# A change to a kernel

A Trainium2 kernel in Tile for eight cores. Each change is traced through the code before it is run; then its result is given, and at the end why.

## The inputs

From the reference program:

~~~python
kernel_name = 'mk_prb_d1_jaxref_r8_249ffe'
~~~

The reference program's inputs, by name, type and shape, before any split over the cores:

~~~text
L0_attn_u: bfloat16 [2, 2048, 128]
L0_attn_in_proj_w: bfloat16 [642, 128]
L0_attn_conv_w: bfloat16 [384, 1, 4]
L0_attn_conv_b: bfloat16 [384]
L0_attn_dt_bias: bfloat16 [2]
L0_attn_A_log: bfloat16 [2]
L0_attn_D_param: bfloat16 [2]
L0_attn_norm_w: bfloat16 [256]
L0_attn_out_proj_w: bfloat16 [128, 256]
L0_ffn_gate_w: bfloat16 [8, 128]
L0_ffn_w1: bfloat16 [8, 341, 128]
L0_ffn_w2: bfloat16 [8, 341, 128]
L0_ffn_w3: bfloat16 [8, 128, 341]
~~~

## The kernel

This version passes the check below.

~~~python
import contextlib
import numpy as np
import concourse.bass as bass
from concourse import mybir
BF = mybir.dt.bfloat16
F32 = mybir.dt.float32
ACT = mybir.ActivationFunctionType
ALU = mybir.AluOpType
ALL = ("core_a", "core_b", "hbm")
GROUPS = [list(range(8))]
M3 = (113, 113, 115)
BUFS = {"m": 2, "h1": 2, "h2": 2, "acc0": 1, "acc1": 1}
def input_shard_spec():
    return {
        "L0_ffn_w1": (ALL, None, None),
        "L0_ffn_w2": (ALL, None, None),
        "L0_ffn_w3": (ALL, None, None),
    }
def core_table():
    t = np.zeros((8, 128, 8), np.float32)
    for r in range(8):
        j = r % 4
        t[r, :, 0] = 1.0 if j > 0 else 0.0
        t[r, :, 1] = 1.0 if j > 0 else 0.0
        t[r, :, 2] = 1.0 if j > 1 else 0.0
        t[r, :, 3] = 1.0 if j > 2 else 0.0
        t[r, :, 4] = 1.0 - t[r, :, 2]
        t[r, :, 5] = 1.0 - t[r, :, 3]
    return t
def kernel(tc, ins, outs):
    nc = tc.nc
    pe, dve, act, pool, sp = nc.tensor, nc.vector, nc.scalar, nc.gpsimd, nc.sync
    u = ins["L0_attn_u"].rearrange("b l d -> (b l) d")
    ins = {k: (v[tuple(slice(None) for _ in v.shape)]) for k, v in ins.items()}
    win = ins["L0_attn_in_proj_w"]
    pid = nc.partition_id()
    table = nc.inline_tensor(core_table(), name="core_table")
    AP = bass.AP
    with (
        tc.sbuf_pool(name="sb", bufs=1) as sb,
        tc.sbuf_pool(name="rot", bufs=3) as rot,
        tc.psum_pool(name="ps", bufs=1) as ps,
        contextlib.ExitStack() as stack,
    ):
        walls = [sb.tile([128, 8, 2 * m + 128], BF, name=f"wall{j}") for j, m in enumerate(M3)]
        sall = sb.tile([128, 8, 130], BF, name="sall")
        bigs = [sb.tile([128, 8, 256], BF, name=f"big{h}") for h in range(2)]
        cc = stack.enter_context(tc.collective(replica_groups=GROUPS, shared_outs=[t[:] for t in (*walls, sall, *bigs)], sems=6))
        ET = mybir.EngineType
        stack.enter_context(tc.manual_schedule(engines={ET.Activation, ET.Pool, ET.PE, ET.DVE}))
        incs = []
        def send(k, dst, src):
            incs.append(cc.remote_dma_broadcast_einops(dst[:], src, remote_sem=cc.sems[k], repeat="R p f -> S p R f"))
        def arrived(k, dst):
            cc.wait_inc(cc.sems[k], incs[k], acquire=[dst[:]])
        def bank(name, tag="m"):
            return ps.tile([128, 512], F32, name=name, tag=tag, bufs=BUFS[tag])
        def bankb(name, tag="m"):
            return ps.tile([128, 1024], BF, name=name, tag=tag, bufs=BUFS[tag])
        def bcast_row(ap1d, n):
            return ap1d.unsqueeze(0).broadcast_to([128, n])
        alog = sb.tile([128, 2], BF, name="alog")
        act.dma_start(out=alog[:], in_=bcast_row(ins["L0_attn_A_log"], 2))
        wx = sb.tile([128, 3, 128], BF, name="wx")
        act.dma_start(out=wx[:], in_=win[256:640, :].rearrange("(p j) c -> p j c", j=3))
        cw = sb.tile([128, 3, 4], BF, name="cw")
        act.dma_start(out=cw[:], in_=ins["L0_attn_conv_w"].rearrange("(p j) o k -> p j (o k)", j=3))
        us = sb.tile([128, 5, 128], BF, name="us")
        pool.memset(us[:, 4, :], 0.0)
        onesb = sb.tile([128, 512], BF, name="onesb")
        dve.memset(onesb[:], 1.0)
        sp.dma_start(out=us[:, 0:4, :].rearrange("p (h j) c -> p h (j c)", h=2), in_=u[bass.ds(pid * 512, 512), :].rearrange("(h p j) c -> p h (j c)", h=2, j=2))
        sp.dma_start(out=us[0:3, 4, :], in_=u[bass.ds(((pid + 7) % 8) * 512 + 509, 3), :])
        tab = sb.tile([128, 8], F32, name="tab")
        sp.dma_start(out=tab[:], in_=table[bass.ds(pid, 1), :, :].rearrange("o p k -> p (o k)"))
        dg = sb.tile([10, 128], BF, name="dg")
        pool.dma_start(out=dg[0:2, :], in_=win[640:642, :])
        pool.dma_start(out=dg[2:10, :], in_=ins["L0_ffn_gate_w"][:, :])
        wz = sb.tile([128, 2, 128], BF, name="wz")
        w1n = sb.tile([115, 3, 128], BF, name="w1n")
        w2n = sb.tile([115, 3, 128], BF, name="w2n")
        w3n = sb.tile([128, 341], BF, name="w3n")
        for dst, src in ((w1n, ins["L0_ffn_w1"]), (w2n, ins["L0_ffn_w2"])):
            win3 = AP(tensor=src.tensor, offset=src.offset, ap=[[128, 115], [113 * 128, 3], [1, 128]])
            sp.dma_start(out=dst[:], in_=win3)
        sp.dma_start(out=w3n[:], in_=ins["L0_ffn_w3"][0, :, :])
        dtb = sb.tile([128, 2], BF, name="dtb")
        dve.memset(dtb[:], 0.0)
        sp.dma_start(out=dtb[0:1, :], in_=ins["L0_attn_dt_bias"].unsqueeze(0))
        cbr = sb.tile([128, 384], BF, name="cbr")
        dve.memset(cbr[:], 0.0)
        sp.dma_start(out=cbr[0:1, :], in_=ins["L0_attn_conv_b"].unsqueeze(0))
        sp.dma_start(out=wz[:], in_=win[0:256, :].rearrange("(p j) c -> p j c", j=2))
        dpar = sb.tile([128, 2], BF, name="dpar")
        sp.dma_start(out=dpar[:], in_=bcast_row(ins["L0_attn_D_param"], 2))
        cbc = sb.tile([128, 1], BF, name="cbc")
        for h in range(2):
            sp.dma_start(out=cbc[h * 64:(h + 1) * 64, :], in_=ins["L0_attn_conv_b"][320:384].unsqueeze(1))
        wo = sb.tile([128, 256], BF, name="wo")
        sp.dma_start(out=wo[:], in_=ins["L0_attn_out_proj_w"][:, :])
        nw = sb.tile([128, 2], BF, name="nw")
        sp.dma_start(out=nw[:], in_=ins["L0_attn_norm_w"].rearrange("(h p) -> p h", p=128))
        onesf = sb.tile([128, 128], F32, name="onesf")
        dve.memset(onesf[:], 1.0)
        epst = sb.tile([128, 1], F32, name="epst")
        dve.memset(epst[:], 1e-5)
        identb = sb.tile([128, 128], BF, name="identb")
        pool.affine_select(out=identb[:], in_=onesb[:, 0:128], pattern=[[1, 128]], compare_op=ALU.is_equal, fill=0.0, base=0, channel_multiplier=-1)
        wk = sb.tile([128, 3, 4, 128], BF, name="wk")
        def scale_taps(eng, j):
            eng.tensor_tensor(out=wk[:, j], in0=wx[:, j, :].unsqueeze(1).broadcast_to([128, 4, 128]), in1=cw[:, j, :].unsqueeze(2).broadcast_to([128, 4, 128]), op=ALU.mult)
        for j in range(3):
            scale_taps(pool, j)
        identf = sb.tile([128, 128], F32, name="identf")
        pool.affine_select(out=identf[:], in_=onesf[:], pattern=[[1, 128]], compare_op=ALU.is_equal, fill=0.0, base=0, channel_multiplier=-1)
        upf = sb.tile([128, 128], F32, name="upf")
        pool.affine_select(out=upf[:], in_=onesf[:], pattern=[[1, 128]], compare_op=ALU.is_ge, fill=0.0, base=0, channel_multiplier=-1)
        wss = [sb.tile([128, 2 * m + 128], BF, name=f"ws{j}") for j, m in enumerate(M3)]
        for j, m in enumerate(M3):
            pool.memset(wss[j][96:128, 2 * m:2 * m + 128], 0.0)
        iota = sb.tile([128, 8], F32, name="iota")
        pool.iota(iota[:], pattern=[[1, 8]], base=0, channel_multiplier=0, allow_small_or_imprecise_dtypes=True)
        def warmup(n):
            warm = bank("warm", "acc0")
            for _ in range(n):
                pe.matmul(warm[:], lhsT=onesb[:, 0:128], rhs=onesb[:], start=True, stop=True)
        warmup(7)
        aneg = sb.tile([128, 2], F32, name="aneg")
        act.activation(out=aneg[:], in_=alog[:], func=ACT.Exp)
        st6 = sb.tile([128, 5, 6], F32, name="st6")
        mv = sb.tile([128, 5, 2], F32, name="mv")
        for i in range(5):
            dve.bn_stats(st6[:, i, :], us[:, i, :])
        for i in range(5):
            dve.bn_aggr(mv[:, i, :], st6[:, i, :])
        rstd = sb.tile([128, 5], F32, name="rstd")
        act.activation(out=rstd[:], in_=mv[:, :, 1], func=ACT.Sqrt, bias=epst[:])
        ptu = bankb("ptu")
        for i in range(4):
            pe.transpose(ptu[:, i * 128:(i + 1) * 128], us[:, i, :], identb[:])
        ptd = bankb("ptd", "acc1")
        pe.transpose(ptd[:, 0:10], dg[:, :], identb[0:10, 0:10])
        dgT = sb.tile([128, 10], BF, name="dgT")
        act.copy(dgT[:], ptd[:, 0:10])
        uT = sb.tile([128, 512], BF, name="uT")
        act.copy(uT[:], ptu[:, 0:512])
        pg = bank("pg", "acc1")
        pgv = pg[:, 0:32].rearrange("p (i e) -> p i e", i=4)
        for i in range(4):
            pe.matmul(pgv[:, i, :], lhsT=uT[:, i * 128:(i + 1) * 128], rhs=dgT[:, 2:10], start=True, stop=True)
        pe.matmul(pg[:, 32:40], lhsT=onesb[:, 0:128], rhs=dgT[:, 2:10], start=True, stop=True)
        dve.tensor_scalar(out=aneg[:], in0=aneg[:], scalar1=-1.0, scalar2=None, op0=ALU.mult)
        unused = sb.tile([128, 1], F32, name="unused")
        act.activation(out=unused[:], in_=epst[:], func=ACT.Softplus)
        dve.reciprocal(out=rstd[:], in_=rstd[:])
        dve.tensor_tensor(out=rstd[:, 4:5], in0=rstd[:, 4:5], in1=tab[:, 0:1], op=ALU.mult)
        xn = sb.tile([128, 5, 128], BF, name="xn")
        for i in (4, 0, 1, 2, 3):
            dve.tensor_scalar(out=xn[:, i, :], in0=us[:, i, :], scalar1=mv[:, i, 0:1], scalar2=rstd[:, i:i + 1], op0=ALU.subtract, op1=ALU.mult)
        gs = sb.tile([128, 8], F32, name="gs")
        dve.tensor_copy(gs[:], pg[:, 32:40])
        lg = sb.tile([128, 4, 8], F32, name="lg")
        dve.tensor_tensor(out=lg[:], in0=gs[:].unsqueeze(1).broadcast_to([128, 4, 8]), in1=mv[:, 0:4, 0].unsqueeze(2).broadcast_to([128, 4, 8]), op=ALU.mult)
        dve.tensor_tensor(out=lg[:], in0=pgv, in1=lg[:], op=ALU.subtract)
        dve.tensor_tensor(out=lg[:], in0=lg[:], in1=rstd[:, 0:4].unsqueeze(2).broadcast_to([128, 4, 8]), op=ALU.mult)
        warmup(3)
        ptfs = []
        def expert_T(j):
            m = M3[j]
            pt = ps.tile([128, 384], BF, name=f"ptf{j}", tag="h2" if j else "m", bufs=2)
            pe.transpose(pt[:, 0:m], w1n[0:m, j, :], identb[0:m, 0:m])
            pe.transpose(pt[:, 128:128 + m], w2n[0:m, j, :], identb[0:m, 0:m])
            pe.transpose(pt[0:m, 256:384], w3n[:, j * 113:j * 113 + m], identb[:])
            src = pt[:, 0:256].rearrange("p (a b) -> p a b", a=2)[:, :, 0:m]
            act.copy(wss[j][:, 0:2 * m].rearrange("p (a b) -> p a b", a=2), src)
            act.copy(wss[j][0:m, 2 * m:2 * m + 128], pt[0:m, 256:384])
            send(j, walls[j], wss[j][:])
        expert_T(0)
        warmup(2)
        wT = sb.tile([128, 4, 384], BF, name="wT")
        for hf in range(2):
            pt = bankb("ptw", "h1")
            for kk in range(2):
                for j in range(3):
                    o = kk * 384 + j * 128
                    pe.transpose(pt[:, o:o + 128], wk[:, j, hf * 2 + kk, :], identb[:])
            o = wT[:, hf * 2:hf * 2 + 2, :].rearrange("c k (p j) -> c k j p", j=3)
            i = pt[:, 0:768].rearrange("c (k j p) -> c k j p", k=2, j=3)
            if hf:
                dve.tensor_copy(o, i)
            else:
                act.copy(o, i)
        ptx = bankb("ptx", "acc0")
        pe.transpose(ptx[:, 512:516], xn[0:4, 4, :], identb[0:4, 0:4])
        for i in range(4):
            pe.transpose(ptx[:, i * 128:(i + 1) * 128], xn[:, i, :], identb[:])
        xT = sb.tile([128, 516], BF, name="xT")
        act.copy(xT[:, 1:4], ptx[:, 512:515])
        for h in range(2):
            act.copy(xT[:, 4 + h * 256:260 + h * 256].rearrange("c (p j) -> c j p", j=2), ptx[:, h * 256:(h + 1) * 256].rearrange("c (j p) -> c j p", j=2))
        warmup(2)
        pdt = bank("pdt", "acc1")
        pdv = pdt[:, 0:8].rearrange("p (i h) -> p i h", h=2)
        pe.matmul(pdv, lhsT=onesb[:, 0:128], rhs=dtb[:].unsqueeze(1).broadcast_to([128, 4, 2]), start=True, stop=False, skip_group_check=True)
        for i in range(4):
            pe.matmul(pdv[:, i, :], lhsT=xT[:, 4 + i * 128:132 + i * 128], rhs=dgT[:, 0:2], start=False, stop=True, skip_group_check=True)
        dt = sb.tile([128, 2, 4], F32, name="dt")
        act.activation(out=dt[:], in_=pdv.rearrange("p i h -> p h i"), func=ACT.Softplus)
        dtA = sb.tile([128, 2, 4], F32, name="dtA")
        m8 = sb.tile([128, 4, 8], F32, name="m8")
        for i in range(4):
            dve.max(out=m8[:, i, :], in_=lg[:, i, :])
        ed = sb.tile([128, 4], F32, name="ed")
        dve.tensor_tensor(out=ed[:], in0=m8[:, :, 1], in1=m8[:, :, 0], op=ALU.subtract)
        dve.tensor_tensor(out=dtA[:], in0=dt[:], in1=aneg[:].unsqueeze(2).broadcast_to([128, 2, 4]), op=ALU.mult)
        pxs = {}
        def conv_xb(i):
            px = pxs[i] = bank("px", "h1" if i < 2 else "h2")
            for k in range(4):
                pe.matmul(px[:, 0:320], lhsT=xT[:, i * 128 + k + 1:i * 128 + k + 129], rhs=wT[:, k, 0:320], start=(k == 0), stop=False)
            pe.matmul(px[:, 0:320], lhsT=onesb[:, 0:128], rhs=cbr[:, 0:320], start=False, stop=True)
        ptz = bankb("ptz", "h2")
        for j in range(2):
            pe.transpose(ptz[:, j * 128:(j + 1) * 128], wz[:, j, :], identb[:])
        wzT = sb.tile([128, 256], BF, name="wzT")
        expert_T(1)
        act.copy(wzT[:].rearrange("c (p j) -> c j p", j=2), ptz[:, 0:256].rearrange("c (j p) -> c j p", j=2))
        expert_T(2)
        conv_xb(0)
        pcum = bank("pcum", "acc1")
        pe.matmul(pcum[:, 0:8], lhsT=upf[:], rhs=dtA[:].rearrange("p h i -> p (h i)"), start=True, stop=True)
        conv_xb(1)
        cum = sb.tile([128, 2, 4], F32, name="cum")
        dve.tensor_copy(cum[:], pcum[:, 0:8].rearrange("p (h i) -> p h i", h=2))
        ix = sb.tile([128, 4, 8], mybir.dt.uint32, name="ix")
        for i in range(4):
            dve.max_index(out=ix[:, i, :], in_max=m8[:, i, :], in_values=lg[:, i, :])
        ixf = sb.tile([128, 4, 2], F32, name="ixf")
        dve.tensor_copy(ixf[:], ix[:, :, 0:2])
        oh = sb.tile([128, 2, 4, 8], F32, name="oh")
        for k in range(2):
            dve.tensor_tensor(out=oh[:, k], in0=iota[:].unsqueeze(1).broadcast_to([128, 4, 8]), in1=ixf[:, :, k].unsqueeze(2).broadcast_to([128, 4, 8]), op=ALU.is_equal)
        act.activation(out=ed[:], in_=ed[:], func=ACT.Exp)
        L = sb.tile([128, 2, 4, 128], BF, name="L")
        Ld = sb.tile([128, 2, 4, 128], BF, name="Ld")
        Ec = sb.tile([128, 4, 128], F32, name="Ec")
        for h in range(2):
            pr = bank("pr")
            prv = pr[:].rearrange("p (i t) -> p i t", i=4)
            for i in range(4):
                pe.matmul(prv[:, i, :], lhsT=cum[:, h, i:i + 1].broadcast_to([128, 128]), rhs=identf[:], start=True, stop=True)
            ag = rot.tile([128, 4, 128], F32, name="ag", tag="ag", bufs=2)
            dve.tensor_tensor(out=ag[:], in0=prv, in1=cum[:, h, :].unsqueeze(2).broadcast_to([128, 4, 128]), op=ALU.subtract)
            act.activation(out=Ec[h * 64:(h + 1) * 64], in_=prv[h * 64:(h + 1) * 64], func=ACT.Exp)
            act.activation(out=L[:, h], in_=ag[:], func=ACT.Exp)
            if h == 0:
                tw = sb.tile([128, 2, 4], F32, name="tw")
                dve.tensor_scalar(out=tw[:, 1], in0=ed[:], scalar1=1.0, scalar2=None, op0=ALU.add)
                dve.reciprocal(out=tw[:, 0], in_=tw[:, 1])
                dve.tensor_tensor(out=tw[:, 1], in0=ed[:], in1=tw[:, 0], op=ALU.mult)
                for k in range(2):
                    dve.tensor_tensor(out=oh[:, k], in0=oh[:, k], in1=tw[:, k].unsqueeze(2).broadcast_to([128, 4, 8]), op=ALU.mult)
                route = sb.tile([128, 4, 8], BF, name="route")
                dve.tensor_tensor(out=route[:], in0=oh[:, 0], in1=oh[:, 1], op=ALU.add)
        conv_xb(2)
        conv_xb(3)
        c2w = sb.tile([128, 4, 2, 64], BF, name="c2w")
        for a in range(2):
            pool.tensor_copy(c2w[:, :, a, :], wT[:, :, 320:384])
        cbf = sb.tile([128, 1], F32, name="cbf")
        pool.tensor_copy(cbf[:], cbc[:])
        DI = sb.tile([128, 2, 128], BF, name="DI")
        for h in range(2):
            pool.tensor_tensor(out=DI[:, h, :], in0=identb[:], in1=dpar[:, h:h + 1].broadcast_to([128, 128]), op=ALU.mult)
        nw16 = sb.tile([128, 2], F32, name="nw16")
        pool.tensor_scalar(out=nw16[:], in0=nw[:], scalar1=16.0, scalar2=None, op0=ALU.mult)
        for h in range(2):
            pool.affine_select(out=L[:, h], in_=L[:, h], pattern=[[0, 4], [1, 128]], compare_op=ALU.is_ge, fill=0.0, base=0, channel_multiplier=-1)
            pool.tensor_tensor(out=Ld[:, h], in0=L[:, h], in1=dt[:, h, :].unsqueeze(2).broadcast_to([128, 4, 128]), op=ALU.mult)
        for k in range(3):
            arrived(k, walls[k])
        ptr = bankb("ptr")
        for i in range(4):
            pe.transpose(ptr[0:8, i * 128:(i + 1) * 128], route[:, i, :], identb[:])
        rT = sb.tile([8, 512], BF, name="rT")
        for h in range(2):
            dve.tensor_copy(rT[:, h * 256:(h + 1) * 256].rearrange("c (p j) -> c j p", j=2), ptr[0:8, h * 256:(h + 1) * 256].rearrange("c (j p) -> c j p", j=2))
        Rb = sb.tile([128, 8, 512], BF, name="Rb")
        for e in range(8):
            sp.dma_start(out=Rb[:, e, :], in_=rT[e:e + 1, :].unsqueeze(1).broadcast_to([1, 128, 512]))
        pc = bank("pc", "acc1")
        for k in range(4):
            pe.matmul(pc[:], lhsT=c2w[:, k].rearrange("p a b -> p (a b)"), rhs=xT[:, k + 1:k + 513], start=(k == 0), stop=(k == 3))
        xB = sb.tile([128, 4, 320], BF, name="xB")
        for i in range(4):
            act.activation(out=xB[:, i, :], in_=pxs[i][:, 0:320], func=ACT.Silu)
        C2 = sb.tile([128, 512], BF, name="C2")
        act.activation(out=C2[:], in_=pc[:], func=ACT.Silu, bias=cbf[:])
        sz = sb.tile([128, 2, 512], BF, name="sz")
        def gate_z(h):
            pz = bank("pz")
            pe.matmul(pz[:], lhsT=wzT[:, h * 128:(h + 1) * 128], rhs=xT[:, 4:516], start=True, stop=True)
            act.activation(out=sz[:, h, :], in_=pz[:], func=ACT.Silu)
        xrT = sb.tile([128, 8, 512], BF, name="xrT")
        units = [(hf, j, q) for hf in range(2) for j in range(3) for q in range(4)]
        accs = [None, None]
        live = {}
        def first(n):
            hf, j, q = units[n]
            m, wv = M3[j], walls[j]
            p1 = bank("p1", "h1")
            for e2 in range(2):
                pe.matmul(p1[0:m, e2 * 256:(e2 + 1) * 256], lhsT=wv[:, 2 * q + e2, 0:m], rhs=xT[:, 4 + hf * 256:260 + hf * 256], start=True, stop=True)
            s1 = rot.tile([128, 512], BF, name="s1", tag="s1", bufs=6)
            act.activation(out=s1[0:m, :], in_=p1[0:m, :], func=ACT.Silu)
            live[n] = s1
        def second(n):
            hf, j, q = units[n]
            m, wv = M3[j], walls[j]
            p2 = bank("p2", "h2")
            for e2 in range(2):
                pe.matmul(p2[0:m, e2 * 256:(e2 + 1) * 256], lhsT=wv[:, 2 * q + e2, m:2 * m], rhs=xrT[:, 2 * q + e2, hf * 256:(hf + 1) * 256], start=True, stop=True)
            a = rot.tile([128, 512], BF, name="a", tag="a", bufs=4)
            dve.tensor_tensor(out=a[0:m, :], in0=live[n][0:m, :], in1=p2[0:m, :], op=ALU.mult)
            live[n] = a
        def third(n):
            hf, j, q = units[n]
            m, wv = M3[j], walls[j]
            if accs[hf] is None:
                accs[hf] = ps.tile([128, 2, 128], F32, name="acc", tag=f"acc{hf}", bufs=1)
            av = live.pop(n)[:].rearrange("p (e t j) -> p e j t", e=2, j=2)
            for e2 in range(2):
                for jj in range(2):
                    pe.matmul(accs[hf][:, jj, :], lhsT=av[0:m, e2, jj, :], rhs=wv[0:m, 2 * q + e2, 2 * m:2 * m + 128],
                              start=(j == 0 and q == 0 and e2 == 0 and jj == 0), stop=(j == 2 and q == 3 and e2 == 1), skip_group_check=True)
        o = outs[0].rearrange("b l d -> (b l) d").rearrange("(r h p j) c -> h p r (j c)", r=8, h=2, j=2)
        def finish_half(hf):
            res = sb.tile([128, 2, 128], BF, name=f"res{hf}")
            dve.tensor_tensor(out=res[:], in0=t1[:, 2 * hf:2 * hf + 2], in1=accs[hf][:], op=ALU.add)
            send(4 + hf, bigs[hf], res[:].rearrange("p j c -> p (j c)"))
        def store_half(hf):
            arrived(4 + hf, bigs[hf])
            for q in range(2):
                sp.dma_start(out=o[hf][:, 4 * q:4 * q + 4, :], in_=bigs[hf][:, 4 * q:4 * q + 4, :])
        BT = sb.tile([64, 512], BF, name="BT")
        Bw = sb.tile([128, 4, 2, 64], BF, name="Bw")
        Mt = sb.tile([128, 2, 4, 128], BF, name="Mt")
        R = sb.tile([128, 3, 128], F32, name="R")
        pay = sb.tile([128, 130], BF, name="pay")
        pp = sb.tile([128, 4], F32, name="pp")
        R16 = sb.tile([128, 3, 128], BF, name="R16")
        CP = sb.tile([128, 512], BF, name="CP")
        pq = sb.tile([128, 4, 128], F32, name="pq")
        CE = sb.tile([128, 512], BF, name="CE")
        sel = sb.tile([128, 3, 130], BF, name="sel")
        cf = sb.tile([128, 4], F32, name="cf")
        sin = sb.tile([128, 128], F32, name="sin")
        sinb = sb.tile([128, 128], BF, name="sinb")
        yg = sb.tile([128, 2, 512], BF, name="yg")
        sq = sb.tile([128, 2, 512], BF, name="sq")
        woT = sb.tile([128, 2, 128], BF, name="woT")
        rr = sb.tile([128, 4], F32, name="rr")
        rsx = sb.tile([128, 4], F32, name="rsx")
        rsg = sb.tile([128, 4], mybir.dt.int32, name="rsg")
        rst = sb.tile([128, 4], F32, name="rst")
        t1 = sb.tile([128, 4, 128], F32, name="t1")
        held = {}
        def bt():
            ptb = bankb("ptb")
            for i in range(4):
                pe.transpose(ptb[0:64, i * 128:(i + 1) * 128], xB[:, i, 256:320], identb[:])
            act.copy(BT[:], ptb[0:64, 0:512])
        def weighted_b():
            for h in range(2):
                pool.tensor_tensor(out=Bw[:, :, h, :], in0=xB[:, :, 256:320], in1=Ld[:, h, :, 127].unsqueeze(2).broadcast_to([128, 4, 64]), op=ALU.mult)
        def decays():
            dve.memset(pp[:, 0:1], 1.0)
            dve.tensor_copy(pp[:, 1:2], Ec[:, 0, 127:128])
            for i in range(1, 3):
                dve.tensor_tensor(out=pp[:, i + 1:i + 2], in0=pp[:, i:i + 1], in1=Ec[:, i, 127:128], op=ALU.mult)
            dve.tensor_tensor(out=pay[:, 128:130].bitcast(F32), in0=pp[:, 3:4], in1=Ec[:, 3, 127:128], op=ALU.mult)
        def states():
            psS = bank("psS")
            for i in range(4):
                for h in range(2):
                    pe.matmul(psS[h * 64:(h + 1) * 64, i * 128:(i + 1) * 128], lhsT=Bw[:, i, h, :], rhs=xB[:, i, h * 128:(h + 1) * 128], start=True, stop=True)
            dve.tensor_copy(R[:, 0, :], psS[:, 0:128])
            for i in range(1, 4):
                dst = R[:, i, :] if i < 3 else pay[:, 0:128]
                dve.scalar_tensor_tensor(out=dst, in0=R[:, i - 1, :], scalar=Ec[:, i, 127:128], in1=psS[:, i * 128:(i + 1) * 128], op0=ALU.mult, op1=ALU.add)
            send(3, sall, pay[:])
            pool.tensor_copy(R16[:], R[:])
        def scaled_c():
            pool.tensor_tensor(out=CE[:], in0=C2[:], in1=Ec[:].rearrange("p i t -> p (i t)"), op=ALU.mult)
            pool.tensor_tensor(out=CP[:].rearrange("p (i t) -> p i t", i=4), in0=CE[:].rearrange("p (i t) -> p i t", i=4), in1=pp[:].unsqueeze(2).broadcast_to([128, 4, 128]), op=ALU.mult)
        def gram():
            pgm = held["pgm"] = bank("pgm")
            for i in range(4):
                pe.matmul(pgm[:, i * 128:(i + 1) * 128], lhsT=BT[:, i * 128:(i + 1) * 128], rhs=C2[0:64, i * 128:(i + 1) * 128], start=True, stop=True)
        def mix(h):
            dve.tensor_tensor(out=Mt[:, h], in0=Ld[:, h], in1=held["pgm"][:].rearrange("p (i t) -> p i t", i=4), op=ALU.mult)
            pool.tensor_tensor(out=Mt[:, h], in0=Mt[:, h], in1=DI[:, h, :].unsqueeze(1).broadcast_to([128, 4, 128]), op=ALU.add)
        def carry_in():
            arrived(3, sall)
            dve.tensor_copy(sel[:], sall[:, bass.ds((pid // 4) * 4, 3), :])
            selD = sel[:, :, 128:130].bitcast(F32)
            pool.tensor_scalar(out=cf[:, 3:4], in0=selD[:, 1, :], scalar1=tab[:, 2:3], scalar2=tab[:, 4:5], op0=ALU.mult, op1=ALU.add)
            pool.tensor_scalar(out=cf[:, 2:3], in0=selD[:, 2, :], scalar1=tab[:, 3:4], scalar2=tab[:, 5:6], op0=ALU.mult, op1=ALU.add)
            pool.tensor_scalar(out=cf[:, 1:2], in0=cf[:, 2:3], scalar1=tab[:, 2:3], scalar2=None, op0=ALU.mult)
            pool.tensor_scalar(out=cf[:, 0:1], in0=cf[:, 2:3], scalar1=cf[:, 3:4], scalar2=tab[:, 1:2], op0=ALU.mult, op1=ALU.mult)
        def carry_mix():
            dve.tensor_scalar(out=sin[:], in0=sel[:, 0, 0:128], scalar1=cf[:, 0:1], scalar2=None, op0=ALU.mult)
            dve.scalar_tensor_tensor(out=sin[:], in0=sel[:, 1, 0:128], scalar=cf[:, 1:2], in1=sin[:], op0=ALU.mult, op1=ALU.add)
            dve.scalar_tensor_tensor(out=sinb[:], in0=sel[:, 2, 0:128], scalar=tab[:, 3:4], in1=sin[:], op0=ALU.mult, op1=ALU.add)
        def local_outputs(h):
            py = held[h] = bank("py")
            hs = slice(h * 64, (h + 1) * 64)
            for i in range(4):
                pe.matmul(py[:, i * 128:(i + 1) * 128], lhsT=xB[:, i, h * 128:(h + 1) * 128], rhs=Mt[:, h, i, :], start=(i == 0), stop=False, skip_group_check=True)
            for i in range(1, 4):
                pe.matmul(py[:, i * 128:(i + 1) * 128], lhsT=R16[hs, i - 1, :], rhs=CE[hs, i * 128:(i + 1) * 128], start=False, stop=False, skip_group_check=True)
        def carried_outputs(h):
            hs = slice(h * 64, (h + 1) * 64)
            pe.matmul(held[h][:], lhsT=sinb[hs, :], rhs=CP[hs, :], start=False, stop=True, skip_group_check=True)
            dve.tensor_tensor(out=yg[:, h, :], in0=held[h][:], in1=sz[:, h, :], op=ALU.mult)
            pool.tensor_tensor(out=sq[:, h, :], in0=yg[:, h, :], in1=yg[:, h, :], op=ALU.mult)
        def out_weights():
            pto = bankb("pto")
            for h in range(2):
                pe.transpose(pto[:, h * 128:(h + 1) * 128], wo[:, h * 128:(h + 1) * 128], identb[:])
            for h in range(2):
                act.activation(out=woT[:, h, :], in_=pto[:, h * 128:(h + 1) * 128], func=ACT.Copy, scale=nw16[:, h:h + 1])
        def square_sums():
            pss = held["pss"] = bank("pss")
            sqv = sq[:].rearrange("p h (q t j) -> p h q j t", q=2, j=2)
            for i in range(4):
                for h in range(2):
                    pe.matmul(pss[:, i:i + 1], lhsT=sqv[:, h, i // 2, i % 2, :], rhs=onesb[:, 0:1], start=(h == 0), stop=(h == 1))
            dve.tensor_scalar(out=rsx[:], in0=pss[:, 0:4], scalar1=256e-5, scalar2=None, op0=ALU.add)
            dve.tensor_scalar(out=rsg[:], in0=rsx[:].bitcast(mybir.dt.int32), scalar1=1, scalar2=None, op0=ALU.logical_shift_right)
            dve.tensor_scalar(out=rr[:].bitcast(mybir.dt.int32), in0=rsg[:], scalar1=-1.0, scalar2=float(0x5F3759DF), op0=ALU.mult, op1=ALU.add)
        def newton():
            for _ in range(3):
                pool.tensor_tensor(out=rst[:], in0=rr[:], in1=rr[:], op=ALU.mult)
                pool.tensor_tensor(out=rst[:], in0=rst[:], in1=rsx[:], op=ALU.mult)
                pool.tensor_scalar(out=rst[:], in0=rst[:], scalar1=-0.5, scalar2=1.5, op0=ALU.mult, op1=ALU.add)
                pool.tensor_tensor(out=rr[:], in0=rr[:], in1=rst[:], op=ALU.mult)
        def project():
            pm = held["pm"] = bank("pm")
            ygv = yg[:].rearrange("p h (q t j) -> p h q j t", q=2, j=2)
            for i in range(4):
                for h in range(2):
                    pe.matmul(pm[:, i * 128:(i + 1) * 128], lhsT=ygv[:, h, i // 2, i % 2, :], rhs=woT[:, h, :], start=(h == 0), stop=(h == 1))
        def residual():
            for i in range(4):
                act.activation(out=pq[:, i, :], in_=held["pm"][:, i * 128:(i + 1) * 128], func=ACT.Copy, scale=rr[:, i:i + 1])
            pool.tensor_tensor(out=t1[:], in0=pq[:], in1=us[:, 0:4, :], op=ALU.add)
        def scaled(eng, *es):
            for e in es:
                eng.tensor_tensor(out=xrT[:, e, :], in0=xT[:, 4:516], in1=Rb[:, e, :], op=ALU.mult)
        weighted_b()
        gate_z(0)
        bt()
        gate_z(1)
        decays()
        scaled(dve, 0, 1)
        first(0)
        states()
        gram()
        scaled(pool, 6, 7)
        first(1)
        second(0)
        scaled(dve, 2, 3)
        out_weights()
        first(2)
        second(1)
        scaled(dve, 4, 5)
        scaled_c()
        first(3)
        mix(0)
        mix(1)
        plan = {
            3: [lambda: local_outputs(0)],
            4: [lambda: local_outputs(1)],
            5: [carry_in, carry_mix],
            7: [lambda: carried_outputs(0), lambda: carried_outputs(1)],
            9: [project],
            10: [square_sums, newton],
            14: [residual],
            17: [lambda: finish_half(0)],
            20: [lambda: store_half(0)],
        }
        AHEAD = 4
        for n in range(24):
            if n + AHEAD < 24:
                first(n + AHEAD)
            third(n)
            for f in plan.get(n, ()):
                f()
            if n + 2 < 24:
                second(n + 2)
        finish_half(1)
        store_half(1)
~~~

## The check

Each version is built for the chip and then run in the instruction-level simulator with its race detector on. The run must end, and the outputs must be finite and agree with the reference within bounds. A version can fail by a data race, a semaphore race, a deadlock, NaN or inf, wrong values, a read of memory that it has not written, or a refusal by the build. The simulator fills memory that was never written with NaN and refuses most reads of bytes that still belong to an earlier tile. Tile gives a tile its slot at its first write; tiles of one tag take their slots in the order in which the code first writes them, while other ready work may be reordered; a deadlock over slots is found when the kernel is built.

## Change 1, to the kernel above

~~~diff
--- before.py
+++ after.py
@@ -144,11 +144,6 @@
         act.copy(dgT[:], ptd[:, 0:10])
         uT = sb.tile([128, 512], BF, name="uT")
         act.copy(uT[:], ptu[:, 0:512])
-        pg = bank("pg", "acc1")
-        pgv = pg[:, 0:32].rearrange("p (i e) -> p i e", i=4)
-        for i in range(4):
-            pe.matmul(pgv[:, i, :], lhsT=uT[:, i * 128:(i + 1) * 128], rhs=dgT[:, 2:10], start=True, stop=True)
-        pe.matmul(pg[:, 32:40], lhsT=onesb[:, 0:128], rhs=dgT[:, 2:10], start=True, stop=True)
         dve.tensor_scalar(out=aneg[:], in0=aneg[:], scalar1=-1.0, scalar2=None, op0=ALU.mult)
         unused = sb.tile([128, 1], F32, name="unused")
         act.activation(out=unused[:], in_=epst[:], func=ACT.Softplus)
@@ -157,13 +152,6 @@
         xn = sb.tile([128, 5, 128], BF, name="xn")
         for i in (4, 0, 1, 2, 3):
             dve.tensor_scalar(out=xn[:, i, :], in0=us[:, i, :], scalar1=mv[:, i, 0:1], scalar2=rstd[:, i:i + 1], op0=ALU.subtract, op1=ALU.mult)
-        gs = sb.tile([128, 8], F32, name="gs")
-        dve.tensor_copy(gs[:], pg[:, 32:40])
-        lg = sb.tile([128, 4, 8], F32, name="lg")
-        dve.tensor_tensor(out=lg[:], in0=gs[:].unsqueeze(1).broadcast_to([128, 4, 8]), in1=mv[:, 0:4, 0].unsqueeze(2).broadcast_to([128, 4, 8]), op=ALU.mult)
-        dve.tensor_tensor(out=lg[:], in0=pgv, in1=lg[:], op=ALU.subtract)
-        dve.tensor_tensor(out=lg[:], in0=lg[:], in1=rstd[:, 0:4].unsqueeze(2).broadcast_to([128, 4, 8]), op=ALU.mult)
-        warmup(3)
         ptfs = []
         def expert_T(j):
             m = M3[j]
@@ -175,8 +163,15 @@
             act.copy(wss[j][:, 0:2 * m].rearrange("p (a b) -> p a b", a=2), src)
             act.copy(wss[j][0:m, 2 * m:2 * m + 128], pt[0:m, 256:384])
             send(j, walls[j], wss[j][:])
+        warmup(4)
         expert_T(0)
-        warmup(2)
+        pg = bank("pg", "acc1")
+        pgv = pg[:, 0:32].rearrange("p (i e) -> p i e", i=4)
+        for i in range(4):
+            pe.matmul(pgv[:, i, :], lhsT=uT[:, i * 128:(i + 1) * 128], rhs=dgT[:, 2:10], start=True, stop=True)
+        pe.matmul(pg[:, 32:40], lhsT=onesb[:, 0:128], rhs=dgT[:, 2:10], start=True, stop=True)
+        pgs = sb.tile([128, 40], F32, name="pgs")
+        dve.tensor_copy(pgs[:], pg[:, 0:40])
         wT = sb.tile([128, 4, 384], BF, name="wT")
         for hf in range(2):
             pt = bankb("ptw", "h1")
@@ -186,10 +181,7 @@
                     pe.transpose(pt[:, o:o + 128], wk[:, j, hf * 2 + kk, :], identb[:])
             o = wT[:, hf * 2:hf * 2 + 2, :].rearrange("c k (p j) -> c k j p", j=3)
             i = pt[:, 0:768].rearrange("c (k j p) -> c k j p", k=2, j=3)
-            if hf:
-                dve.tensor_copy(o, i)
-            else:
-                act.copy(o, i)
+            dve.tensor_copy(o, i)
         ptx = bankb("ptx", "acc0")
         pe.transpose(ptx[:, 512:516], xn[0:4, 4, :], identb[0:4, 0:4])
         for i in range(4):
@@ -198,7 +190,6 @@
         act.copy(xT[:, 1:4], ptx[:, 512:515])
         for h in range(2):
             act.copy(xT[:, 4 + h * 256:260 + h * 256].rearrange("c (p j) -> c j p", j=2), ptx[:, h * 256:(h + 1) * 256].rearrange("c (j p) -> c j p", j=2))
-        warmup(2)
         pdt = bank("pdt", "acc1")
         pdv = pdt[:, 0:8].rearrange("p (i h) -> p i h", h=2)
         pe.matmul(pdv, lhsT=onesb[:, 0:128], rhs=dtb[:].unsqueeze(1).broadcast_to([128, 4, 2]), start=True, stop=False, skip_group_check=True)
@@ -207,11 +198,6 @@
         dt = sb.tile([128, 2, 4], F32, name="dt")
         act.activation(out=dt[:], in_=pdv.rearrange("p i h -> p h i"), func=ACT.Softplus)
         dtA = sb.tile([128, 2, 4], F32, name="dtA")
-        m8 = sb.tile([128, 4, 8], F32, name="m8")
-        for i in range(4):
-            dve.max(out=m8[:, i, :], in_=lg[:, i, :])
-        ed = sb.tile([128, 4], F32, name="ed")
-        dve.tensor_tensor(out=ed[:], in0=m8[:, :, 1], in1=m8[:, :, 0], op=ALU.subtract)
         dve.tensor_tensor(out=dtA[:], in0=dt[:], in1=aneg[:].unsqueeze(2).broadcast_to([128, 2, 4]), op=ALU.mult)
         pxs = {}
         def conv_xb(i):
@@ -219,6 +205,13 @@
             for k in range(4):
                 pe.matmul(px[:, 0:320], lhsT=xT[:, i * 128 + k + 1:i * 128 + k + 129], rhs=wT[:, k, 0:320], start=(k == 0), stop=False)
             pe.matmul(px[:, 0:320], lhsT=onesb[:, 0:128], rhs=cbr[:, 0:320], start=False, stop=True)
+        conv_xb(0)
+        lg = sb.tile([128, 4, 8], F32, name="lg")
+        dve.tensor_tensor(out=lg[:], in0=pgs[:, 32:40].unsqueeze(1).broadcast_to([128, 4, 8]), in1=mv[:, 0:4, 0].unsqueeze(2).broadcast_to([128, 4, 8]), op=ALU.mult)
+        dve.tensor_tensor(out=lg[:], in0=pgs[:, 0:32].rearrange("p (i e) -> p i e", i=4), in1=lg[:], op=ALU.subtract)
+        dve.tensor_tensor(out=lg[:], in0=lg[:], in1=rstd[:, 0:4].unsqueeze(2).broadcast_to([128, 4, 8]), op=ALU.mult)
+        pcum = bank("pcum", "acc1")
+        pe.matmul(pcum[:, 0:8], lhsT=upf[:], rhs=dtA[:].rearrange("p h i -> p (h i)"), start=True, stop=True)
         ptz = bankb("ptz", "h2")
         for j in range(2):
             pe.transpose(ptz[:, j * 128:(j + 1) * 128], wz[:, j, :], identb[:])
@@ -226,12 +219,13 @@
         expert_T(1)
         act.copy(wzT[:].rearrange("c (p j) -> c j p", j=2), ptz[:, 0:256].rearrange("c (j p) -> c j p", j=2))
         expert_T(2)
-        conv_xb(0)
-        pcum = bank("pcum", "acc1")
-        pe.matmul(pcum[:, 0:8], lhsT=upf[:], rhs=dtA[:].rearrange("p h i -> p (h i)"), start=True, stop=True)
-        conv_xb(1)
         cum = sb.tile([128, 2, 4], F32, name="cum")
         dve.tensor_copy(cum[:], pcum[:, 0:8].rearrange("p (h i) -> p h i", h=2))
+        m8 = sb.tile([128, 4, 8], F32, name="m8")
+        for i in range(4):
+            dve.max(out=m8[:, i, :], in_=lg[:, i, :])
+        ed = sb.tile([128, 4], F32, name="ed")
+        dve.tensor_tensor(out=ed[:], in0=m8[:, :, 1], in1=m8[:, :, 0], op=ALU.subtract)
         ix = sb.tile([128, 4, 8], mybir.dt.uint32, name="ix")
         for i in range(4):
             dve.max_index(out=ix[:, i, :], in_max=m8[:, i, :], in_values=lg[:, i, :])
@@ -262,7 +256,13 @@
                     dve.tensor_tensor(out=oh[:, k], in0=oh[:, k], in1=tw[:, k].unsqueeze(2).broadcast_to([128, 4, 8]), op=ALU.mult)
                 route = sb.tile([128, 4, 8], BF, name="route")
                 dve.tensor_tensor(out=route[:], in0=oh[:, 0], in1=oh[:, 1], op=ALU.add)
+        conv_xb(1)
         conv_xb(2)
+        ptr = bankb("ptr")
+        for i in range(4):
+            pe.transpose(ptr[0:8, i * 128:(i + 1) * 128], route[:, i, :], identb[:])
+        rT = sb.tile([8, 512], BF, name="rT")
+        dve.tensor_copy(rT[:].rearrange("c (h p j) -> c h j p", h=2, j=2), ptr[0:8, 0:512].rearrange("c (h j p) -> c h j p", h=2, j=2))
         conv_xb(3)
         c2w = sb.tile([128, 4, 2, 64], BF, name="c2w")
         for a in range(2):
@@ -279,12 +279,6 @@
             pool.tensor_tensor(out=Ld[:, h], in0=L[:, h], in1=dt[:, h, :].unsqueeze(2).broadcast_to([128, 4, 128]), op=ALU.mult)
         for k in range(3):
             arrived(k, walls[k])
-        ptr = bankb("ptr")
-        for i in range(4):
-            pe.transpose(ptr[0:8, i * 128:(i + 1) * 128], route[:, i, :], identb[:])
-        rT = sb.tile([8, 512], BF, name="rT")
-        for h in range(2):
-            dve.tensor_copy(rT[:, h * 256:(h + 1) * 256].rearrange("c (p j) -> c j p", j=2), ptr[0:8, h * 256:(h + 1) * 256].rearrange("c (j p) -> c j p", j=2))
         Rb = sb.tile([128, 8, 512], BF, name="Rb")
         for e in range(8):
             sp.dma_start(out=Rb[:, e, :], in_=rT[e:e + 1, :].unsqueeze(1).broadcast_to([1, 128, 512]))
@@ -459,19 +453,16 @@
             for e in es:
                 eng.tensor_tensor(out=xrT[:, e, :], in0=xT[:, 4:516], in1=Rb[:, e, :], op=ALU.mult)
         weighted_b()
-        gate_z(0)
         bt()
-        gate_z(1)
         decays()
+        first(0)
         scaled(dve, 0, 1)
-        first(0)
         states()
         gram()
         scaled(pool, 6, 7)
         first(1)
         second(0)
         scaled(dve, 2, 3)
-        out_weights()
         first(2)
         second(1)
         scaled(dve, 4, 5)
@@ -480,13 +471,15 @@
         mix(0)
         mix(1)
         plan = {
+            0: [lambda: gate_z(0)],
+            1: [lambda: gate_z(1), out_weights],
             3: [lambda: local_outputs(0)],
-            4: [lambda: local_outputs(1)],
-            5: [carry_in, carry_mix],
-            7: [lambda: carried_outputs(0), lambda: carried_outputs(1)],
-            9: [project],
-            10: [square_sums, newton],
-            14: [residual],
+            4: [carry_in, lambda: local_outputs(1)],
+            6: [carry_mix],
+            8: [lambda: carried_outputs(0), lambda: carried_outputs(1)],
+            10: [project],
+            11: [square_sums, newton],
+            15: [residual],
             17: [lambda: finish_half(0)],
             20: [lambda: store_half(0)],
         }
~~~

### Trace

1. Hunks in order.
 - `pg`/`pgv` and its five matmuls leave their early place.
 - `gs`, `lg` and `warmup(3)` leave the DVE and PE streams.
 - `warmup(4)` (tag `acc0`) now precedes `expert_T(0)`. `pg` (tag `acc1`) follows it, with a new `pgs` [128, 40] F32 filled by `dve.tensor_copy`.
 - Both `ptw` halves are evacuated by DVE. `warmup(2)` is dropped twice.
 - `m8`/`ed` move behind the `cum` copy.
 - `conv_xb(0)`, `lg` and `pcum` now precede `ptz`.
 - `conv_xb(1)` moves behind the `pr` loop. `ptr`/`rT` go between `conv_xb(2)` and `conv_xb(3)`, with one `rT` copy instead of two.
 - `gate_z` and `out_weights` move into the plan. `first(0)` swaps with `scaled(dve, 0, 1)`.
 - `carry_in` goes to trip 4, `carry_mix` to 6, `carried_outputs` to 8, `project` to 10, `square_sums`/`newton` to 11 and `residual` to 15.

2. Names. Is anything read before it exists? `pgv` is now used only for the matmul outputs. `gs` has no remaining reader. `lg` is built from `pgs[:, 32:40]` and `pgs[:, 0:32]`, before `dve.max` and `max_index`. `m8` precedes `ed` and `ix`; `ed` precedes `act.activation(out=ed[:]...Exp)`. `warmup` is defined above its new call. Closed.

3. `pgs` contents. The four matmuls write columns 0:8, 8:16, 16:24 and 24:32 of `pg`, and the fifth writes 32:40. The copy reads 0:40, so every byte was written. Each matmul has `start=True` and nothing accumulates later. The Trainium skill (PSUM) says that `first_mm` clears bits and not data, so the earlier columns survive. `pgs` costs 160 bytes and `gs` gave back 32, so space growth is small.

4. `lg` arithmetic. It was gs·mean, then pg minus that, then times rstd. The new lines do the same with F32 copies. `rstd[:, 0:4]` is already the reciprocal, and only column 4 is scaled by `tab`. Both inputs now lie in SBUF and start at partition 0, which is legal for `tensor_tensor`. Same values.

5. Tag `acc1`, one slot: `ptd`, `pg`, `pdt`, `pcum`, `pc`, then the second accumulator.
 - `pg` needs the `dgT` copy, which sits earlier on ACT.
 - `pdt` needs the `pgs` copy. On DVE that stands behind `xn`, whose inputs are `us`, `mv`, `rstd`; none waits for a later PE instruction.
 - `pcum` needs the `dt` Softplus; ACT reaches it after the `xT` copies, which need `ptx`, earlier on PE. `pcum` also needs `dtA`, and DVE issues that before `lg` and before `cum`.
 - `pc` needs the `cum` copy, issued long before on DVE.
 - The accumulator is written at trip 12, after `C2` has read `pc`. No cycle.

6. Tag `acc0`: `warm`, `warm`, `ptx`, accumulator 0. The warm tiles have no reader and come free when their matmuls finish. `ptx` is released by three ACT copies. `third(0)` writes the accumulator much later. Dropping the other warmups removes tiles only; none produced data.

7. Tag `h1`, two slots: `ptw`, `ptw`, `px0`, `px1`, then the `p1` tiles. `px0` needs the first `wT` copy, now on DVE. DVE order is `pgs`, `wT` half 0, `wT` half 1, `dtA`. Does `dtA` waiting on `dt` hold back either copy? It comes after both. `px1` needs the second copy, also done. `first(0)` takes `px0`'s slot after `xB[0]`'s Silu, before it on ACT. Tag `h2`: `ptz`, `ptf1`, `ptf2`, `px2`, `px3`, `p2`. `ptf2` needs `ptf1` read by the copies of `expert_T(1)`, which ACT issues before the `wzT` copy and the copies of `expert_T(2)`. `px2` and `px3` need ACT's evacuations of `ptz` and `ptf2`, issued before. Closed.

8. The DVE `wT` copy for half 0 uses the same access patterns as half 1: partition, k, j, p, with a bf16 PSUM read into SBUF. The Trainium skill (PSUM) lets VectorE read PSUM in any dtype. Legal.

9. Tag `m`, two slots: `ptu`, `ptf0`, `pr0`, `pr1`, `ptr`, `ptb`, `psS`, `pgm`, `pz0`, `pz1`, `pto`, `py0`, `py1`, `pm`, `pss`. By hand:
 - `ptr` needs `pr0` read by `ag` (DVE) and by `Ec` (ACT). It reads `route`, which DVE makes after `tw`, which needs the Exp of `ed`. ACT issues that Exp before `Ec` for h=0, and its input is made on DVE before the loop. While PE stands at `ptr`, `pr1`'s matmuls and `conv_xb(2)` are already issued, so the h=1 `ag` can finish.
 - `ptb` needs `pr1`, released by `ag` and `Ec` of h=1.
 - `psS` needs the `rT` copy, on DVE before `decays`.
 - `pgm` needs the `BT` copy, which is also its operand's producer.
 - `pz0` needs `states` on DVE to finish reading `psS`.
 - `pz1` needs `mix(1)` to read `pgm` or `sz[0]`'s Silu to read `pz0`. DVE holds `mix(0)` and `mix(1)` ahead of `second(2)`; before them stand `second(0)` and `second(1)`, whose `p2` matmuls PE issued before the loop. Closed.
 - `pto` needs `sz[0]`'s Silu, `py0` needs `sz[1]`'s, `py1` needs the two `woT` copies. All are on ACT, issued by trip 1.
 - `pm` and `pss` need the `yg` products of trip 8; they come at trips 10 and 11.

10. `rT` copy. Output `c (h p j) -> c h j p`: element (h, j, p) goes to h·256 + 2p + j. Input `c (h j p)`: h·256 + j·128 + p. For h=0, j=1, p=3: source 131, target 7. For h=1, j=1, p=127: source 511, target 511. This equals the old two copies, and 8 partitions by 512 columns are all written by four transposes. The `Rb` DMAs still follow it.

11. Loop data. `s1` has 6 slots: at trip n `first(n+4)` is written while `second(n+1)` has been issued, so three are in use. `a` has 4: `a(n+2)` replaces `a(n-2)`, already read by `third(n-2)`. `second(0)` reads `xrT` 0 and 1 and `second(3)` reads 6 and 7; all eight are written before the loop. `first(0)` reads `walls[0]` after `arrived(0, ...)`, and reads no `xrT`.

12. Moved consumers. `sz` is written at trips 0 and 1 and read at 8. `woT` is written at 1 and read at 10. `cf`, from Pool at trip 4, is read at 6; `sinb`, from 6, is read at 8. `rr` is made at 11 and read at 15; `t1`, from 15, is read by `finish_half(0)` at 17, when `accs[0]` has been complete since trip 11. PE never waits for `t1`.

13. Does `carry_in` one trip earlier risk a cross-core stall? `arrived(3, sall)` matches `send(3, ...)` in `states`, issued before the loop on every core and needing no other core's `sall`. Semaphores 0 to 5 keep one send and one wait each. The engine that performs the wait is not shown, but whichever it is, the send stands ahead of it.

14. Weighing. Every slot chain closes, values are unchanged, and no unwritten byte is read. The riskiest access is `pz1` in the slot of `pgm` or of `pz0` at trip 1, closed by `mix(1)` standing before the loop. Next is `pdt` behind `pgs`, closed by the DVE copy placed before `wT`. The forecast is a pass.

Verdict before the run: it passes the check (chance of passing: 89 in 100).

### Result

The version passed the check.

## Why change 1 passed

A near version deadlocked:

~~~text
concourse.bass_interp.DeadlockException: Deadlock detected!
Tile pdt_274 (needed by I-275, InstMatmult from kernel.py::193) is waiting for a slot of tag 'acc1' of pool 'ps' (bufs=1); all of that tag's slots are held by pg_241.
If the tiles on a line above must be live at the same time, raise bufs= for their tag or give some of them another tag.
Core 0, ins I-276, InstMatmult from kernel.py::195 deadlocked waiting for instruction I-275, InstMatmult from kernel.py::193 to start in instruction I-276
Core 0, ins I-277, InstMatmult from kernel.py::195 deadlocked waiting for instruction I-276, InstMatmult from kernel.py::195 to start in instruction I-277
[cut]
~~~

From that version to this one:

~~~diff
--- before.py
+++ after.py
@@ -171,4 +171,6 @@
             pe.matmul(pgv[:, i, :], lhsT=uT[:, i * 128:(i + 1) * 128], rhs=dgT[:, 2:10], start=True, stop=True)
         pe.matmul(pg[:, 32:40], lhsT=onesb[:, 0:128], rhs=dgT[:, 2:10], start=True, stop=True)
+        pgs = sb.tile([128, 40], F32, name="pgs")
+        dve.tensor_copy(pgs[:], pg[:, 0:40])
         wT = sb.tile([128, 4, 384], BF, name="wT")
         for hf in range(2):
@@ -205,9 +207,7 @@
             pe.matmul(px[:, 0:320], lhsT=onesb[:, 0:128], rhs=cbr[:, 0:320], start=False, stop=True)
         conv_xb(0)
-        gs = sb.tile([128, 8], F32, name="gs")
-        dve.tensor_copy(gs[:], pg[:, 32:40])
         lg = sb.tile([128, 4, 8], F32, name="lg")
-        dve.tensor_tensor(out=lg[:], in0=gs[:].unsqueeze(1).broadcast_to([128, 4, 8]), in1=mv[:, 0:4, 0].unsqueeze(2).broadcast_to([128, 4, 8]), op=ALU.mult)
-        dve.tensor_tensor(out=lg[:], in0=pgv, in1=lg[:], op=ALU.subtract)
+        dve.tensor_tensor(out=lg[:], in0=pgs[:, 32:40].unsqueeze(1).broadcast_to([128, 4, 8]), in1=mv[:, 0:4, 0].unsqueeze(2).broadcast_to([128, 4, 8]), op=ALU.mult)
+        dve.tensor_tensor(out=lg[:], in0=pgs[:, 0:32].rearrange("p (i e) -> p i e", i=4), in1=lg[:], op=ALU.subtract)
         dve.tensor_tensor(out=lg[:], in0=lg[:], in1=rstd[:, 0:4].unsqueeze(2).broadcast_to([128, 4, 8]), op=ALU.mult)
         pcum = bank("pcum", "acc1")
~~~

Tag `acc1` has one slot, and its tiles follow in code order: `ptd`, `pg`, `pdt`, `pcum`, `pc`, then an accumulator. So `pdt` can be first written only after the last read of `pg`.

DVE is listed in `tc.manual_schedule(engines=...)`, and the outcome fits its instructions keeping code order there. The DVE line for `dtA` reads `dt`. `dt` is the Softplus of `pdv`, which the `pdt` matmuls write.

In the near version the reads of `pg` (the `gs` copy and the subtraction from `pgv`) stood after `conv_xb(0)`, hence behind `dtA` on DVE. That closes a cycle: `pdt` waits for the slot, the slot for the late reads, those reads for `dtA`, and `dtA` for `dt` and so for `pdt`. The message names the slot half: `pdt_274` waits for `acc1`, "all of that tag's slots are held by pg_241". The DVE half is read from the code, as the printed part of the message does not show it.

Here `dve.tensor_copy(pgs[:], pg[:, 0:40])` stands before the `wT` copies and `dtA`. It needs only the five `pg` matmuls and earlier DVE work, and it is the only read of `pg`. The later `lg` lines read `pgs` in SBUF, so they hold no bank. The near version's deadlock arose at build, so no program reached a chip.

The trace in hindsight. Step 5 decided it: it saw that `pdt` needs the `pgs` copy and that nothing ahead of that copy on DVE waits for a later PE instruction, and step 14 named that copy again, though it ranked `pz1` as riskier. Step 12 is false in "PE never waits for `t1`": `finish_half(0)` at trip 17 reads `t1` on DVE ahead of the product of `second(19)`, which the matmuls of `third(19)` read, so PE waits for it indirectly. No cycle follows, since `t1` comes from trips 10, 11 and 15. Step 13 is false in supposing that some engine performs the wait: by default `cc.wait_inc` executes nothing and holds no engine, and the `sel` copy, which reads `sall`, waits for the count. Its conclusion stands. The pass settles the doubts over slots; the chip is not run.

To carry over. When reads of a PSUM tile in a one-slot tag are moved later on an in-order engine, check that its last read still precedes any instruction on that engine that depends on the tag's next tile.
